# A change to a kernel

A Trainium2 kernel in Tile for eight cores. Each change is traced through the code before it is run; then its result is given, and at the end why.

## The inputs

From the reference program:

~~~python
kernel_name = 'mk_xattn_ffn_d1_seqx_r8_21a750'
~~~

The reference program's inputs, by name, type and shape, before any split over the cores:

~~~text
x: bfloat16 [16, 128, 256]
ctx_2048: bfloat16 [16, 128, 256]
L0_xattn_Wq: bfloat16 [256, 256]
L0_xattn_Wk: bfloat16 [64, 256]
L0_xattn_Wv: bfloat16 [64, 256]
L0_xattn_Wfc: bfloat16 [256, 256]
L0_xattn_bfc: bfloat16 [256]
L0_ffn_w_router: bfloat16 [256, 16]
L0_ffn_we1: bfloat16 [16, 256, 128]
L0_ffn_we3: bfloat16 [16, 256, 128]
L0_ffn_we2: bfloat16 [16, 128, 256]
L0_ffn_ws1: bfloat16 [256, 512]
L0_ffn_ws3: bfloat16 [256, 512]
L0_ffn_ws2: bfloat16 [512, 256]
~~~

## The kernel

This version passes the check below.

~~~python
from concourse import bass, libnrt, mybir
BF = mybir.dt.bfloat16
F32 = mybir.dt.float32
ACT = mybir.ActivationFunctionType
ALU = mybir.AluOpType
AX = mybir.AxisListType
ENG = mybir.EngineType
CORES = ("core_a", "core_b", "hbm")
D = 256
E = 16
def input_shard_spec():
    return {
        "x": (CORES, None, None),
        "ctx_2048": (CORES, None, None),
    }
def kernel(tc, ins, outs):
    nc = tc.nc
    out = outs[0]
    with (
        tc.sbuf_pool(name="const", bufs=1) as cp,
        tc.sbuf_pool(name="work", bufs=2) as wp,
        tc.psum_pool(name="big", bufs=2) as pbig,
        tc.psum_pool(name="sm", bufs=2) as psm,
        tc.psum_pool(name="avp", bufs=1) as pav,
        tc.psum_pool(name="flp", bufs=1) as pfl,
    ):
        def ctile(shape, dt, name):
            return cp.tile(shape, dt, name=name)
        xt = ctile([128, 2, D], BF, "xt")
        ct = ctile([128, 2, D], BF, "ct")
        wq = ctile([128, 2, D], BF, "wq")
        wk = ctile([64, D], BF, "wk")
        wv = ctile([64, D], BF, "wv")
        wfc = ctile([128, 2, D], BF, "wfc")
        bfc = ctile([1, D], BF, "bfc")
        wr = ctile([128, 2, E], BF, "wr")
        we1 = ctile([128, E, 2, 128], BF, "we1")
        we3 = ctile([128, E, 2, 128], BF, "we3")
        we2 = ctile([128, E, D], BF, "we2")
        ws1 = ctile([128, 2, 512], BF, "ws1")
        ws3 = ctile([128, 2, 512], BF, "ws3")
        ws2 = ctile([128, 4, D], BF, "ws2")
        nc.sync.dma_start(out=xt[:, 0], in_=ins["x"][0])
        nc.scalar.dma_start(out=ct[:], in_=ins["ctx_2048"][:].rearrange("b p d -> p b d"))
        nc.sync.dma_start(out=wk[:], in_=ins["L0_xattn_Wk"][:])
        nc.sync.dma_start(out=wq[:], in_=ins["L0_xattn_Wq"][:].rearrange("(t p) d -> p t d", p=128))
        nc.sync.dma_start(out=xt[:, 1], in_=ins["x"][1])
        nc.sync.dma_start(out=wv[:], in_=ins["L0_xattn_Wv"][:])
        ident = ctile([128, 128], BF, "ident")
        mk4 = ctile([128, 4, 4], F32, "mk4")
        mask = ctile([128, 4], F32, "mask")
        nhalf = ctile([128, 1], F32, "nhalf")
        ones = ctile([1, 128], BF, "ones")
        dummy = ctile([1, 1], F32, "dummy")
        vaug = ctile([128, 2, 8, 9], BF, "vaug")
        def dma_weights():
            nc.sync.dma_start(out=wfc[:], in_=ins["L0_xattn_Wfc"][:].rearrange("(t p) d -> p t d", p=128))
            nc.sync.dma_start(out=bfc[:], in_=ins["L0_xattn_bfc"][:].unsqueeze(0))
            nc.sync.dma_start(out=wr[:], in_=ins["L0_ffn_w_router"][:].rearrange("(p t) e -> p t e", t=2))
            nc.sync.dma_start(out=ws1[:], in_=ins["L0_ffn_ws1"][:].rearrange("(p t) h -> p t h", t=2))
            nc.sync.dma_start(out=ws3[:], in_=ins["L0_ffn_ws3"][:].rearrange("(p t) h -> p t h", t=2))
            nc.sync.dma_start(out=ws2[:], in_=ins["L0_ffn_ws2"][:].rearrange("(t p) d -> p t d", p=128))
            for q in range(4):
                es = slice(4 * q, 4 * q + 4)
                nc.sync.dma_start(out=we1[:, es], in_=ins["L0_ffn_we1"][es].rearrange("e (p t) h -> p e t h", t=2))
                nc.sync.dma_start(out=we3[:, es], in_=ins["L0_ffn_we3"][es].rearrange("e (p t) h -> p e t h", t=2))
                nc.sync.dma_start(out=we2[:, es], in_=ins["L0_ffn_we2"][es].rearrange("e p d -> p e d"))
        dma_weights()
        def w(shape, dt, tag, bufs=2):
            return wp.tile(shape, dt, name=tag, tag=tag, bufs=bufs)
        def sm(shape, dt, name):
            return psm.tile(shape, dt, name=name, tag="sm")
        def avt(shape, dt, name):
            return pav.tile(shape, dt, name=name, tag="av")
        zt = ctile([128, 512], BF, "zt")
        scr = []
        def fill(n, cols=128):
            if not scr:
                scr.append(pfl.tile([128, 512], F32, name="fill", tag="fill"))
            for _ in range(n):
                nc.tensor.matmul(scr[0][:, 0:cols], lhsT=zt[:, 0:128], rhs=zt[:, 0:cols], start=True, stop=True)
        def bn(src):
            st = w([128, 6], F32, "st")
            nc.vector.bn_stats(st[:], src)
            return st
        def center(src, st):
            mv = w([128, 2], F32, "mv")
            rs = w([128, 1], F32, "rs")
            nc.vector.bn_aggr(mv[:], st[:])
            nc.vector.tensor_scalar_add(rs[:], mv[:, 1:2], 1e-5)
            nc.gpsimd.tensor_tensor(out=rs[:], in0=rs[:], in1=nhalf[:], op=ALU.pow)
            xc = w([128, D], BF, "xc")
            nc.vector.tensor_scalar(out=xc[:], in0=src, scalar1=mv[:, 0:1], scalar2=None, op0=ALU.subtract)
            return xc, rs
        def diag(rs):
            dg = w([128, 128], BF, "dg")
            nc.vector.tensor_scalar(out=dg[:], in0=ident[:], scalar1=rs[:], scalar2=None, op0=ALU.mult)
            return dg
        def flat(t):
            return t[:].rearrange("p a b -> p (a b)")
        ctT = ctile([128, 2, 2, 128], BF, "ctT")
        wkT = ctile([128, 2, 8, 4, 8], BF, "wkT")
        wvT = ctile([128, 2, 64], BF, "wvT")
        wqT = ctile([128, 2, 2, 128], BF, "wqT")
        wfcT = ctile([128, 2, 2, 128], BF, "wfcT")
        kTm = ctile([128, 2, 2, 4, 128], BF, "kTm")
        qT = ctile([128, 2, 2, 128], BF, "qT")
        mask_b = mask[:].unsqueeze(2).broadcast_to([128, 4, 128])
        def ctx_T(b):
            ps = sm([128, 2, 128], BF, "ctps") if b == 0 else avt([128, 2, 128], BF, "ctps")
            for kt in range(2):
                nc.tensor.transpose(ps[:, kt], ct[:, b, kt * 128:(kt + 1) * 128], ident[:])
            nc.scalar.copy(ctT[:, b], ps[:])
        def wk_T():
            ps = sm([128, 2, 64], BF, "wkps")
            for kt in range(2):
                nc.tensor.transpose(ps[:, kt], wk[:, kt * 128:(kt + 1) * 128], ident[0:64, 0:64])
            for kt in range(2):
                nc.vector.tensor_copy(wkT[:, kt], ps[:, kt].rearrange("p (g d) -> p g d", d=8)
                                      .unsqueeze(2).broadcast_to([128, 8, 4, 8]))
        def wv_T():
            ps = sm([128, 2, 64], BF, "wvps")
            for kt in range(2):
                nc.tensor.transpose(ps[:, kt], wv[:, kt * 128:(kt + 1) * 128], ident[0:64, 0:64])
            nc.vector.tensor_copy(wvT[:], ps[:])
        wqps = {}
        def wq_T(ft):
            ps = pbig.tile([128, 2, 128], BF, name="wqps", tag="big")
            for kt in range(2):
                nc.tensor.transpose(ps[:, kt], wq[:, ft, kt * 128:(kt + 1) * 128], ident[:])
            wqps[ft] = ps
        def wq_copy(ft):
            nc.scalar.copy(wqT[:, ft], wqps[ft][:])
        def wfc_T():
            ps = sm([128, 4, 128], BF, "wfps")
            for i in range(4):
                nc.tensor.transpose(ps[:, i], wfc[:, i % 2, (i // 2) * 128:(i // 2 + 1) * 128], ident[:])
            nc.vector.tensor_copy(wfcT[:].rearrange("p a b c -> p (a b c)"), flat(ps))
        def v_proj(b):
            ps = sm([128, 64], F32, "vps")
            for kt in range(2):
                nc.tensor.matmul(ps[:], lhsT=ctT[:, b, kt], rhs=wvT[:, kt], start=kt == 0, stop=kt == 1)
            nc.vector.tensor_copy(vaug[:, b, :, 0:8], ps[:].rearrange("p (g d) -> p g d", d=8))
        def k_mm(ps, b, gs):
            for kt in range(2):
                nc.tensor.matmul(ps, lhsT=wkT[:, kt, gs * 4:(gs + 1) * 4].rearrange("p g r d -> p (g r d)"),
                                 rhs=ctT[:, b, kt], start=kt == 0, stop=kt == 1)
        kps0 = {}
        def k_proj0(gs):
            kps0[gs] = (avt if gs == 0 else sm)([128, 128], F32, "kps")
            k_mm(kps0[gs][:], 0, gs)
        def k_mask_dve(gs):
            nc.vector.tensor_tensor(out=kTm[:, 0, gs], in0=kps0[gs][:].unsqueeze(1).broadcast_to([128, 4, 128]),
                                    in1=mask_b, op=ALU.mult)
        def k_mask_act(gs, hh):
            nc.scalar.activation(out=kTm[:, 0, gs, hh], in_=kps0[gs][:], func=ACT.Copy, scale=mask[:, hh:hh + 1])
        def k_proj1():
            ps = avt([128, 2, 128], F32, "kps1")
            for gs in range(2):
                k_mm(ps[:, gs], 1, gs)
            kt1 = w([128, 2, 128], BF, "kt1", bufs=1)
            nc.vector.tensor_copy(kt1[:], ps[:])
            for gs in range(2):
                nc.gpsimd.tensor_tensor(out=kTm[:, 1, gs], in0=kt1[:, gs].unsqueeze(1).broadcast_to([128, 4, 128]),
                                        in1=mask_b, op=ALU.mult)
        xnTs = {}
        def xn_T(b, xc, dg):
            ps = sm([128, 2, 128], F32, "xnps")
            for kt in range(2):
                nc.tensor.matmul(ps[:, kt], lhsT=xc[:, kt * 128:(kt + 1) * 128], rhs=dg[:], start=True, stop=True)
            xnT = w([128, 2, 128], BF, "xnT")
            nc.vector.tensor_copy(xnT[:], ps[:])
            xnTs[b] = xnT
        def q_mm(ps, b, gs):
            for kt in range(2):
                nc.tensor.matmul(ps, lhsT=wqT[:, gs, kt], rhs=xnTs[b][:, kt], start=kt == 0, stop=kt == 1)
        def q_proj0(gs):
            ps = sm([128, 128], F32, "qps")
            q_mm(ps[:], 0, gs)
            nc.vector.tensor_copy(qT[:, 0, gs], ps[:])
        def q_proj1():
            ps = sm([128, 2, 128], F32, "qps1")
            for gs in range(2):
                q_mm(ps[:, gs], 1, gs)
            nc.vector.tensor_copy(qT[:, 1], ps[:])
        exs = {}
        avs = {}
        def scores(b, c):
            gs, gp = divmod(c, 2)
            sc = pbig.tile([128, 2, 4, 128], F32, name="sc", tag="big")
            for hh in range(4):
                for j in range(2):
                    r = 32 * (gp * 2 + j)
                    nc.tensor.matmul(sc[:, j, hh], lhsT=kTm[r:r + 32, b, gs, hh], rhs=qT[r:r + 32, b, gs],
                                     start=True, stop=True)
            ex = w([128, 8, 128], BF, "ex", bufs=8)
            nc.scalar.activation(out=flat(ex), in_=sc[:].rearrange("p a b c -> p (a b c)"), func=ACT.Exp,
                                 scale=8 ** -0.5)
            exs[b, c] = ex
        def av(b, c):
            if c == 0:
                avs[b] = pav.tile([128, 32, 9], F32, name="av", tag="av")
            for j in range(2):
                for hh in range(4):
                    nc.tensor.matmul(avs[b][:, c * 8 + j * 4 + hh], lhsT=exs[b, c][:, j * 4 + hh],
                                     rhs=vaug[:, b, c * 2 + j], start=True, stop=True)
        oTs = {}
        def attn_out(b):
            t = avs[b]
            rec = w([128, 32], F32, "rec")
            nc.vector.reciprocal(rec[:], t[:, :, 8])
            o = w([128, 32, 8], BF, "o")
            nc.vector.tensor_tensor(out=o[:], in0=t[:, :, 0:8], in1=rec[:].unsqueeze(2).broadcast_to([128, 32, 8]),
                                    op=ALU.mult)
            os_[b] = o
        os_ = {}
        def attn_T(b):
            o = os_[b]
            ps = sm([128, 2, 128], BF, "ops")
            for gs in range(2):
                nc.tensor.transpose(ps[:, gs], o[:, gs * 16:(gs + 1) * 16].rearrange("p a b -> p (a b)"), ident[:])
            oT = w([128, 2, 128], BF, "oT")
            nc.vector.tensor_copy(oT[:], ps[:])
            oTs[b] = oT
        xs, xTs, cws, fpss = {}, {}, {}, {}
        def fc_pre(b):
            fps = sm([128, D], F32, "fps")
            nc.tensor.matmul(fps[:], lhsT=ident[:], rhs=xt[:, b], start=True, stop=False)
            nc.tensor.matmul(fps[:], lhsT=ones[:], rhs=bfc[:], start=False, stop=False)
            fpss[b] = fps
        def fc(b):
            fps = fpss[b]
            for kt in range(2):
                nc.tensor.matmul(fps[:], lhsT=oTs[b][:, kt], rhs=wfcT[:, kt].rearrange("p a b -> p (a b)"),
                                 start=False, stop=kt == 1)
        def ln2(b, xc, rs):
            dg = diag(rs)
            x1 = w([128, D], F32, "x1")
            (nc.vector.tensor_copy if b == 0 else nc.scalar.copy)(x1[:], fpss[b][:])
            xs[b] = x1
            ps = sm([128, 2, 128], F32, "x2ps")
            for kt in range(2):
                nc.tensor.matmul(ps[:, kt], lhsT=xc[:].rearrange("p (k t) -> p k t", t=2)[:, :, kt], rhs=dg[:],
                                 start=True, stop=True)
            xT = w([128, 2, 128], BF, "xT")
            nc.vector.tensor_copy(xT[:], ps[:])
            xTs[b] = xT
        rt = {}
        lpss = {}
        def router_mm(b):
            lps = pfl.tile([128, E], F32, name="lps", tag="fill")
            for kt in range(2):
                nc.tensor.matmul(lps[:], lhsT=xTs[b][:, kt], rhs=wr[:, kt], start=kt == 0, stop=kt == 1)
            lpss[b] = lps
        def router_a(b):
            lps = lpss[b]
            lg = w([128, E], F32, "lg")
            nc.vector.tensor_copy(lg[:], lps[:])
            m8 = w([128, 8], F32, "m8")
            nc.vector.max(m8[:], lg[:])
            nhm = w([128, 1], F32, "nhm")
            nc.vector.tensor_scalar_mul(nhm[:], m8[:, 0:1], -0.5)
            th = w([128, E], F32, "th")
            nc.scalar.activation(out=th[:], in_=lg[:], func=ACT.Tanh, scale=0.5, bias=nhm[:])
            nc.vector.memset(m8[:, 4:8], 3e38)
            mr = w([128, E], F32, "mr")
            nc.vector.match_replace(mr[:], m8[:], lg[:], -3e38)
            rt[b] = th, mr
        def router_b(b):
            th, mr = rt[b]
            den = w([128, E], F32, "den")
            nc.vector.tensor_scalar(out=den[:], in0=th[:], scalar1=-1.0, scalar2=1.0, op0=ALU.mult, op1=ALU.add)
            nc.vector.reciprocal(den[:], den[:])
            ew = w([128, E], F32, "ew")
            nc.vector.scalar_tensor_tensor(out=ew[:], in0=th[:], scalar=1.0, in1=den[:], op0=ALU.add, op1=ALU.mult)
            es = w([128, E], F32, "es")
            ssum = w([128, 1], F32, "ssum")
            nc.vector.scalar_tensor_tensor(out=es[:], in0=mr[:], scalar=-3e38, in1=ew[:], op0=ALU.is_equal,
                                           op1=ALU.mult, accum_out=ssum[:])
            nc.vector.reciprocal(ssum[:], ssum[:])
            cw = w([128, E], BF, "cw")
            nc.vector.tensor_scalar(out=cw[:], in0=es[:], scalar1=ssum[:], scalar2=0.8, op0=ALU.mult, op1=ALU.mult)
            cws[b] = cw
        def cw_bcast(b):
            ps = pfl.tile([E, 128], BF, name="cwps", tag="fill")
            nc.tensor.transpose(ps[:], cws[b][:], ident[:])
            cwT = w([E, 128], BF, "cwT")
            nc.scalar.copy(cwT[:], ps[:])
            dr = tc.dram_tile([E, 128], BF, name=f"cwd{b}")
            nc.sync.dma_start(out=dr[:], in_=cwT[:])
            cb = w([128, E, 128], BF, "cb")
            nc.sync.dma_start(out=cb[:], in_=dr[:].unsqueeze(0).broadcast_to([128, E, 128]))
            cbs[b] = cb
        gts, yps_, ys, cbs = {}, {}, {}, {}
        order = [(b, q) for b in range(2) for q in range(-1, 4)]
        sls = {}
        hps = {}
        def Hmm(i, v):
            b, q = order[i]
            if v == 0:
                hps[i] = pbig.tile([128, 2, 4, 128], F32, name="hp", tag="big")
            for u in range(4):
                for kt in range(2):
                    lw = (ws1, ws3)[v][:, kt, u * 128:(u + 1) * 128] if q < 0 else (we1, we3)[v][:, 4 * q + u, kt]
                    nc.tensor.matmul(hps[i][:, v, u], lhsT=lw, rhs=xTs[b][:, kt], start=kt == 0, stop=kt == 1)
        def Hact(i):
            b, q = order[i]
            hp = hps[i]
            sl = w([128, 512], BF, "sl", bufs=4)
            nc.scalar.activation(out=sl[:], in_=hp[:, 0].rearrange("p a b -> p (a b)"), func=ACT.Silu)
            h3 = w([128, 512], BF, "h3", bufs=4)
            nc.scalar.activation(out=h3[:], in_=hp[:, 1].rearrange("p a b -> p (a b)"), func=ACT.Copy,
                                 scale=0.2 if q < 0 else 1.0)
            sls[i] = sl, h3
        def H(i):
            Hmm(i, 0)
            Hmm(i, 1)
            Hact(i)
        def G(i):
            sl, h3 = sls[i]
            g1 = w([128, 4, 128], BF, "g1", bufs=10)
            nc.vector.tensor_tensor(out=flat(g1), in0=h3[:], in1=sl[:], op=ALU.mult)
            gts[i] = g1
        def M(i):
            b, q = order[i]
            g = w([128, 4, 128], BF, "g", bufs=8)
            nc.vector.tensor_tensor(out=g[:], in0=gts[i][:], in1=cbs[b][:, 4 * q:4 * q + 4], op=ALU.mult)
            gts[i] = g
        def O(i):
            b, q = order[i]
            first, last = q < 0, q == 3
            if first:
                yps_[b] = (avt, sm)[b]([128, D], F32, "yps")
            for u in range(4):
                rw = ws2[:, u] if q < 0 else we2[:, 4 * q + u]
                nc.tensor.matmul(yps_[b][:], lhsT=gts[i][:, u], rhs=rw, start=first and u == 0,
                                 stop=last and u == 3)
        def Y(b):
            y = w([128, D], BF, "yo")
            nc.vector.tensor_tensor(out=y[:], in0=yps_[b][:], in1=xs[b][:], op=ALU.add)
            ys[b] = y
        with tc.manual_schedule(engines={ENG.PE, ENG.Activation, ENG.DVE, ENG.Pool}):
            nc.gpsimd.memset(ident[:], 0.0)
            nc.gpsimd.affine_select(out=ident[:], in_=ident[:], compare_op=ALU.not_equal, fill=1.0,
                                    base=0, pattern=[[-1, 128]], channel_multiplier=1)
            nc.gpsimd.memset(mk4[:], 1.0)
            nc.gpsimd.affine_select(out=mk4[:], in_=mk4[:], compare_op=ALU.is_ge, fill=0.0,
                                    base=0, pattern=[[-32, 4], [-8, 4]], channel_multiplier=1)
            nc.gpsimd.affine_select(out=mk4[:], in_=mk4[:], compare_op=ALU.is_ge, fill=0.0,
                                    base=7, pattern=[[32, 4], [8, 4]], channel_multiplier=-1)
            nc.vector.memset(dummy[:], 0.0)
            nc.vector.memset(zt[:], 0.0)
            fill(5, 512)
            fill(1)
            nc.scalar.activation(out=dummy[:], in_=dummy[:], func=ACT.Exp)
            nc.vector.memset(nhalf[:], -0.5)
            nc.vector.memset(ones[:], 1.0)
            nc.vector.memset(vaug[:], 1.0)
            nc.vector.tensor_reduce(out=mask[:], in_=mk4[:].rearrange("p g h -> p h g"), axis=AX.X, op=ALU.add)
            xc0, rs0 = center(xt[:, 0], bn(xt[:, 0]))
            ctx_T(0)
            wk_T()
            fill(4)
            dg0 = diag(rs0)
            k_proj0(0)
            fill(1)
            st1 = bn(xt[:, 1])
            xn_T(0, xc0, dg0)
            wq_T(0)
            wq_T(1)
            k_proj0(1)
            fill(2)
            k_mask_act(0, 0)
            k_mask_act(0, 1)
            wq_copy(0)
            k_mask_act(0, 2)
            k_mask_act(0, 3)
            q_proj0(0)
            wq_copy(1)
            k_mask_dve(1)
            fill(2)
            ctx_T(1)
            scores(0, 0)
            q_proj0(1)
            xc1, rs1 = center(xt[:, 1], st1)
            scores(0, 1)
            fill(4)
            wfc_T()
            dg1 = diag(rs1)
            wv_T()
            k_proj1()
            scores(0, 2)
            fill(2)
            xn_T(1, xc1, dg1)
            scores(0, 3)
            v_proj(0)
            fill(4)
            q_proj1()
            av(0, 0)
            av(0, 1)
            av(0, 2)
            fill(2)
            av(0, 3)
            fc_pre(0)
            scores(1, 0)
            attn_out(0)
            v_proj(1)
            scores(1, 1)
            fill(2)
            attn_T(0)
            scores(1, 2)
            fill(6)
            fc(0)
            st = bn(fpss[0][:])
            fill(2)
            xc, rs = center(fpss[0][:], st)
            av(1, 0)
            av(1, 1)
            scores(1, 3)
            fill(10)
            ln2(0, xc, rs)
            fill(2)
            av(1, 2)
            av(1, 3)
            attn_out(1)
            Hmm(0, 0)
            Hmm(0, 1)
            attn_T(1)
            Hact(0)
            router_mm(0)
            fc_pre(1)
            Hmm(1, 0)
            fc(1)
            Hmm(1, 1)
            Hact(1)
            router_a(0)
            st = bn(fpss[1][:])
            xc, rs = center(fpss[1][:], st)
            G(0)
            H(2)
            ln2(1, xc, rs)
            H(3)
            router_mm(1)
            router_b(0)
            G(1)
            router_a(1)
            H(4)
            cw_bcast(0)
            G(2)
            router_b(1)
            O(0)
            H(5)
            cw_bcast(1)
            G(3)
            H(6)
            G(4)
            H(7)
            G(5)
            O(5)
            H(8)
            G(6)
            M(1)
            M(2)
            H(9)
            G(7)
            M(3)
            M(4)
            for i in range(1, 5):
                O(i)
            G(8)
            M(6)
            G(9)
            M(7)
            Y(0)
            O(6)
            O(7)
            M(8)
            O(8)
            M(9)
            O(9)
            Y(1)
        everys = [ctile([128, 8, D], BF, f"every{b}") for b in range(2)]
        ov = out[:].rearrange("(r b) p d -> b p r d", b=2)
        with tc.collective(replica_groups=[list(range(8))], shared_outs=[everys[0][:], everys[1][:]], sems=2) as cc:
            for b in range(2):
                for arm in tc.SwitchCoreId([ENG.Pool, ENG.SP], n=128):
                    me = arm.logical % 8
                    base = arm.logical - me
                    phys = [libnrt.logical_to_physical_core_id(base + r, arm.node_id_4, trn_type="TRN2")
                            for r in range(8)]
                    masks = [libnrt.get_dma_mask_from_physical(p, phys[0]) for p in phys]
                    if me == 0:
                        cc.wait_entry_barrier(synchronizes=[everys[b][:]])
                        cc.wait_inc(cc.sems[b], sum(bin(m).count("1") for m in masks[1:]), acquire=[everys[b][:]])
                        nc.sync.dma_start(out=ov[b][:, 1:8], in_=everys[b][:, 1:8])
                        nc.sync.dma_start(out=ov[b][:, 0], in_=ys[b][:])
                    else:
                        dst = libnrt.PhysicalAddress.from_phys(phys[0], node_id=arm.node_id_4)
                        cc.remote_dma(everys[b][:, me], ys[b][:], remote_sem=cc.sems[b], pid=dst.pnc,
                                      routing_id=dst.rid, dma_engine_mask=masks[me])
~~~

## The check

Each version is built for the chip and then run in the instruction-level simulator with its race detector on. The run must end, and the outputs must be finite and agree with the reference within bounds. A version can fail by a data race, a semaphore race, a deadlock, NaN or inf, wrong values, a read of memory that it has not written, or a refusal by the build. The simulator fills memory that was never written with NaN and refuses most reads of bytes that still belong to an earlier tile. Tile gives a tile its slot at its first write; tiles of one tag take their slots in the order in which the code first writes them, while other ready work may be reordered; a deadlock over slots is found when the kernel is built. The race detector takes semaphore waits and drains, with what follows from them, as order. Queue order serves between TensorE's matmuls and transposes, except in the row-tile case below; on another engine it does not order a compute instruction's write after an earlier compute instruction's read, whatever the distance. It also counts as data races, when nothing orders them, two engines on one PSUM bank and 32-partition quadrant, reads included; two matmuls from different row tiles of one tiling mode into one bank and quadrant; and two Pool instructions in which different Q7 cores both read or both write the same 16 partitions, the cores being counted from each operand's start partition. A wait on an engine's compute instruction covers its earlier compute instructions. Most reads of SBUF or PSUM bytes last written under another tensor's name are refused, padding included.

## Change 1, to the kernel above

~~~diff
--- before.py
+++ after.py
@@ -8,6 +8,7 @@
 CORES = ("core_a", "core_b", "hbm")
 D = 256
 E = 16
+SHIFT = 32.0
 def input_shard_spec():
     return {
         "x": (CORES, None, None),
@@ -49,6 +50,7 @@
         ident = ctile([128, 128], BF, "ident")
         mk4 = ctile([128, 4, 4], F32, "mk4")
         mask = ctile([128, 4], F32, "mask")
+        shift = ctile([128, 1], F32, "shift")
         nhalf = ctile([128, 1], F32, "nhalf")
         ones = ctile([1, 128], BF, "ones")
         dummy = ctile([1, 1], F32, "dummy")
@@ -195,7 +197,7 @@
                                      start=True, stop=True)
             ex = w([128, 8, 128], BF, "ex", bufs=8)
             nc.scalar.activation(out=flat(ex), in_=sc[:].rearrange("p a b c -> p (a b c)"), func=ACT.Exp,
-                                 scale=8 ** -0.5)
+                                 scale=8 ** -0.5, bias=shift[:])
             exs[b, c] = ex
         def av(b, c):
             if c == 0:
@@ -207,13 +209,27 @@
         oTs = {}
         def attn_out(b):
             t = avs[b]
-            rec = w([128, 32], F32, "rec")
-            nc.vector.reciprocal(rec[:], t[:, :, 8])
+            rec = recs[:, b]
+            nc.vector.reciprocal(rec, t[:, :, 8])
             o = w([128, 32, 8], BF, "o")
-            nc.vector.tensor_tensor(out=o[:], in0=t[:, :, 0:8], in1=rec[:].unsqueeze(2).broadcast_to([128, 32, 8]),
+            nc.vector.tensor_tensor(out=o[:], in0=t[:, :, 0:8], in1=rec.unsqueeze(2).broadcast_to([128, 32, 8]),
                                     op=ALU.mult)
             os_[b] = o
         os_ = {}
+        recs = ctile([128, 2, 32], F32, "recs")
+        clamped = ctile([128, 2, 32], F32, "clamped")
+        fine = ctile([128, 1], F32, "fine")
+        onec = ctile([128, 1], F32, "onec")
+        flag = ctile([1, 1], mybir.dt.int32, "flag")
+        def guard_a():
+            nc.gpsimd.tensor_scalar(out=clamped[:], in0=recs[:], scalar1=1e-25, scalar2=1e30, op0=ALU.max, op1=ALU.min)
+        def guard_b():
+            nc.vector.scalar_tensor_tensor(out=clamped[:], in0=clamped[:], scalar=1.0, in1=recs[:], op0=ALU.mult,
+                                           op1=ALU.is_equal, accum_out=fine[:])
+        def guard_c():
+            ps = pfl.tile([1, 1], F32, name="flps", tag="fill")
+            nc.tensor.matmul(ps[:], lhsT=fine[:], rhs=onec[:], start=True, stop=True)
+            nc.vector.tensor_scalar(out=flag[:], in0=ps[:], scalar1=8192.0, scalar2=None, op0=ALU.not_equal)
         def attn_T(b):
             o = os_[b]
             ps = sm([128, 2, 128], BF, "ops")
@@ -222,7 +238,8 @@
             oT = w([128, 2, 128], BF, "oT")
             nc.vector.tensor_copy(oT[:], ps[:])
             oTs[b] = oT
-        xs, xTs, cws, fpss = {}, {}, {}, {}
+        xTs, cws, fpss = {}, {}, {}
+        xs = [ctile([128, D], F32, f"x1{b}") for b in range(2)]
         def fc_pre(b):
             fps = sm([128, D], F32, "fps")
             nc.tensor.matmul(fps[:], lhsT=ident[:], rhs=xt[:, b], start=True, stop=False)
@@ -235,9 +252,8 @@
                                  start=False, stop=kt == 1)
         def ln2(b, xc, rs):
             dg = diag(rs)
-            x1 = w([128, D], F32, "x1")
+            x1 = xs[b]
             (nc.vector.tensor_copy if b == 0 else nc.scalar.copy)(x1[:], fpss[b][:])
-            xs[b] = x1
             ps = sm([128, 2, 128], F32, "x2ps")
             for kt in range(2):
                 nc.tensor.matmul(ps[:, kt], lhsT=xc[:].rearrange("p (k t) -> p k t", t=2)[:, :, kt], rhs=dg[:],
@@ -291,7 +307,8 @@
             cb = w([128, E, 128], BF, "cb")
             nc.sync.dma_start(out=cb[:], in_=dr[:].unsqueeze(0).broadcast_to([128, E, 128]))
             cbs[b] = cb
-        gts, yps_, ys, cbs = {}, {}, {}, {}
+        gts, yps_, cbs = {}, {}, {}
+        ys = [ctile([128, D], BF, f"y{b}") for b in range(2)]
         order = [(b, q) for b in range(2) for q in range(-1, 4)]
         sls = {}
         hps = {}
@@ -329,16 +346,69 @@
         def O(i):
             b, q = order[i]
             first, last = q < 0, q == 3
-            if first:
+            if first and b not in yps_:
                 yps_[b] = (avt, sm)[b]([128, D], F32, "yps")
             for u in range(4):
                 rw = ws2[:, u] if q < 0 else we2[:, 4 * q + u]
                 nc.tensor.matmul(yps_[b][:], lhsT=gts[i][:, u], rhs=rw, start=first and u == 0,
                                  stop=last and u == 3)
         def Y(b):
-            y = w([128, D], BF, "yo")
-            nc.vector.tensor_tensor(out=y[:], in0=yps_[b][:], in1=xs[b][:], op=ALU.add)
-            ys[b] = y
+            nc.vector.tensor_tensor(out=ys[b][:], in0=yps_[b][:], in1=xs[b][:], op=ALU.add)
+        def attn_max(b):
+            avs[b] = pfl.tile([128, 32, 9], F32, name="avm", tag="fill")
+            for g in range(8):
+                gs, r = g // 4, 32 * (g % 4)
+                sc = sm([128, 4, 128], F32, "scm")
+                nc.tensor.matmul(flat(sc), lhsT=qT[r:r + 32, b, gs], rhs=kTm[r:r + 32, b, gs].rearrange("p h k -> p (h k)"),
+                                 start=True, stop=True)
+                mx = w([128, 4], F32, "mx")
+                nc.vector.tensor_reduce(out=mx[:], in_=sc[:], axis=AX.X, op=ALU.max)
+                df = w([128, 4, 128], F32, "df")
+                nc.vector.tensor_tensor(out=df[:], in0=sc[:], in1=mx[:].unsqueeze(2).broadcast_to([128, 4, 128]),
+                                        op=ALU.subtract)
+                exm = w([128, 4, 128], BF, "exm")
+                nc.scalar.activation(out=flat(exm), in_=flat(df), func=ACT.Exp, scale=8 ** -0.5)
+                pt = pbig.tile([128, 4, 128], BF, name="pt", tag="big")
+                for hh in range(4):
+                    nc.tensor.transpose(pt[:, hh], exm[:, hh], ident[:])
+                exT = w([128, 4, 128], BF, "exT")
+                nc.vector.tensor_copy(exT[:], pt[:])
+                for hh in range(4):
+                    nc.tensor.matmul(avs[b][:, g * 4 + hh], lhsT=exT[:, hh], rhs=vaug[:, b, g], start=True, stop=True)
+        def redo(b):
+            attn_max(b)
+            attn_out(b)
+            attn_T(b)
+            fc_pre(b)
+            fc(b)
+            mv = w([128, 2], F32, "mv")
+            nc.vector.bn_aggr(mv[:], bn(fpss[b][:])[:])
+            rs = w([128, 1], F32, "rs")
+            nc.vector.tensor_scalar_add(rs[:], mv[:, 1:2], 1e-5)
+            nc.scalar.activation(out=rs[:], in_=rs[:], func=ACT.Sqrt)
+            nc.vector.reciprocal(rs[:], rs[:])
+            xc = w([128, D], BF, "xc")
+            nc.vector.tensor_scalar(out=xc[:], in0=fpss[b][:], scalar1=mv[:, 0:1], scalar2=None, op0=ALU.subtract)
+            ln2(b, xc, rs)
+            router_mm(b)
+            router_a(b)
+            router_b(b)
+            cb = w([128, E, 128], BF, "cb")
+            for j in range(4):
+                ps = sm([128, 4, 128], F32, "cbps")
+                for u in range(4):
+                    e = 4 * j + u
+                    nc.tensor.matmul(ps[:, u], lhsT=cws[b][:, e:e + 1].broadcast_to([128, 128]), rhs=ident[:],
+                                     start=True, stop=True)
+                nc.scalar.copy(cb[:, 4 * j:4 * j + 4], ps[:])
+            cbs[b] = cb
+            for i in range(5 * b, 5 * b + 5):
+                H(i)
+                G(i)
+                if order[i][1] >= 0:
+                    M(i)
+                O(i)
+            Y(b)
         with tc.manual_schedule(engines={ENG.PE, ENG.Activation, ENG.DVE, ENG.Pool}):
             nc.gpsimd.memset(ident[:], 0.0)
             nc.gpsimd.affine_select(out=ident[:], in_=ident[:], compare_op=ALU.not_equal, fill=1.0,
@@ -354,6 +424,8 @@
             fill(1)
             nc.scalar.activation(out=dummy[:], in_=dummy[:], func=ACT.Exp)
             nc.vector.memset(nhalf[:], -0.5)
+            nc.vector.memset(shift[:], -SHIFT)
+            nc.gpsimd.memset(onec[:], 1.0)
             nc.vector.memset(ones[:], 1.0)
             nc.vector.memset(vaug[:], 1.0)
             nc.vector.tensor_reduce(out=mask[:], in_=mk4[:].rearrange("p g h -> p h g"), axis=AX.X, op=ALU.add)
@@ -437,12 +509,14 @@
             st = bn(fpss[1][:])
             xc, rs = center(fpss[1][:], st)
             G(0)
+            guard_a()
             H(2)
             ln2(1, xc, rs)
             H(3)
             router_mm(1)
             router_b(0)
             G(1)
+            guard_b()
             router_a(1)
             H(4)
             cw_bcast(0)
@@ -452,6 +526,7 @@
             H(5)
             cw_bcast(1)
             G(3)
+            guard_c()
             H(6)
             G(4)
             H(7)
@@ -471,14 +546,19 @@
             M(6)
             G(9)
             M(7)
-            Y(0)
             O(6)
             O(7)
             M(8)
             O(8)
             M(9)
             O(9)
-            Y(1)
+            rv = nc.values_load(flag[0:1, 0:1], engines=[ENG.PE, ENG.Activation, ENG.DVE], min_val=0, max_val=1)
+            with tc.If(rv == 0) as cond:
+                Y(0)
+                Y(1)
+            with cond.Else():
+                for b in range(2):
+                    redo(b)
         everys = [ctile([128, 8, D], BF, f"every{b}") for b in range(2)]
         ov = out[:].rearrange("(r b) p d -> b p r d", b=2)
         with tc.collective(replica_groups=[list(range(8))], shared_outs=[everys[0][:], everys[1][:]], sems=2) as cc:
~~~

### Trace

1. Hunks in diff order:
 - `SHIFT = 32.0` is a Python constant.
 - `shift` is a [128,1] F32 const tile.
 - `scores` gains `bias=shift[:]` on its Exp.
 - `attn_out` writes `recs[:, b]` instead of a work tile.
 - New const tiles `recs`, `clamped`, `fine`, `onec`, `flag`; `guard_a` on Pool, `guard_b` on DVE, `guard_c` on PE and DVE through tag "fill".
 - `xs` and `ys` become const tiles, and `ln2`, `Y` write them.
 - `O` skips allocation if `b in yps_`.
 - `attn_max` and `redo` use tags "fill", "sm", "big" and new work tags mx, df, exm, exT.
 - Memsets of `shift` and `onec` are added; the guards are placed; `Y(0)`, `Y(1)` move to an `If`, with `redo` in the `Else`.

2. The bias. `nc.vector.memset(shift[:], -SHIFT)` stands before `scores(0, 0)`, and it is a whole-tile write under the same name. A [128,1] pointer bias is a legal ACTIVATE operand. Could the shift ruin the numbers? Each exponential becomes exp(s−32), about 1.3e-14 at s=0. bf16 keeps the fp32 exponent range, so it would underflow only near s of −55. The ninth column of `vaug` is 1.0, so a denominator over 128 keys is about 1.6e-12 and its reciprocal about 6e11. Numerator and denominator carry the same factor, and relative rounding is unchanged. The values stay finite.

3. Guard arithmetic. `guard_a` is called after G(0), and both `attn_out` calls come earlier, so both halves of `recs` are written: 2 × 32 columns. The clamp is [1e-25, 1e30], and 6e11 passes unchanged. `guard_b` computes `(clamped*1.0) is_equal recs`, giving 64 ones per partition. Does `accum_out` add? The existing `ssum` uses `accum_out` with `op1=ALU.mult` and needs a sum for the router weights, so it adds. `fine` is 64. `guard_c` sums 128 × 64 = 8192 exactly in fp32, and `not_equal` 8192.0 gives 0. A leading NaN or zero denominator would give 1. On ordinary inputs the flag is 0 and the first arm runs.

4. Legality of the guards. Pool reads `recs` and writes `clamped`, both SBUF. `guard_b` has two SBUF inputs starting at partition 0, and its in-place output has the same access pattern as in0. The matmul takes fp32 `fine` and `onec`, both [128,1], and writes [1,1] at partition 0 of a bank. DVE then reads that single PSUM operand and writes int32 to SBUF. `onec` is memset by Pool at the start.

5. Tag "fill", one slot. Order of first writes: scr, lps(0), lps(1), cwps(0), cwps(1), flps, then avm, lps in the other arm. Last `fill` is before `av(1, 2)`, ahead of `router_mm(0)`. cwps(1) is read by the ACT copy inside `cw_bcast(1)`, before `guard_c`. flps is read by the DVE compare. PE therefore waits at `guard_c` on work that stands earlier on ACT. ACT's copy needs cw(1) from `router_b(1)`, issued earlier on DVE. There is no cycle.

6. Engine neighbours. Pool's `guard_a` follows the pow of `center(fpss[1][:], st)` and waits on DVE's `attn_out(1)`. DVE's `guard_b` waits on Pool, which waits for nothing later than itself. DVE rewriting `clamped` after Pool wrote it, and reading `recs`, are tracked tile dependencies, so waits are generated. No cycle arises.

7. Moved `Y(0)`. It released yps_[0] in the single "av" slot; does anything later want that slot? After `O(0)` the only allocations are hp tiles, `yps_[1]` in "sm", cwps and flps. None takes "av". `xs` is now const, and `Y` reads what `ln2` wrote under the same name.

8. Slots in the `Else`, which the build must still allocate. In `redo(0)` `yps_[1]` is alive, since `O(5)` wrote it and `Y(1)` reads it in both arms, so "sm" offers one slot. Run g=0: `scm` is written, read by the max and by df, then free; g=1 the same; g=7 the same. Next `ops` is freed by the oT copy before `fc_pre`. Then `fps` holds the slot; does `x2ps` want it while fps is live? fps's readers are bn_stats, the xc subtract and the x1 copy, and all precede `x2ps` in `ln2`. Then x2ps is freed by the xT copy, and `cbps` j=0..3 are each freed by `nc.scalar.copy`. One slot suffices throughout.

9. Other tags there. "fill": avm is freed by `attn_out`, before `router_mm`. "av": `yps_[0]` is not reallocated thanks to `b not in yps_`; its first matmul at q=-1 has `start=True`, which clears the bank's bits. "big": pt is one bank inside a two-bank slot, freed by the exT copy; hp(8), hp(9) ended with `Hact`. "cb": the old tiles end with M(4) and M(9). "g1" with 10 and "g" with 8 slots free up as `O` consumes them, and all old consumers precede the `If`. PSUM banks: 4+2+1+1 = 8, unchanged. SBUF growth is a few KiB per added tag, against a total far below the limit.

10. `Else` semantics. Score rows: `r = 32*(g%4)`, gs = g//4, target `g*4+hh`. The old index c*8+j*4+hh with c*2+j = g agrees, and `vaug[:, b, g]` agrees. Row tiles change with g, but each `scm` matmul into a reused slot waits for DVE's readers of the previous one, which waited on that previous matmul, so row tiles do not overlap in a bank. `df` takes one PSUM input. `cbps` with lhsT broadcast gives cw[n,e] on every partition, matching `cb`. `redo` uses no Pool and no DMA.

11. The branch. `values_load` lists PE, Activation, DVE, which are exactly the engines inside the two arms. `flag` is written before it by DVE under its own name. Pool and SP do not branch; they read `ys` after the `If`. In the arm taken, DVE writes both `ys` tiles, and Tile generates the semaphores towards `cc.remote_dma` and the output DMA. How the builder equalises counts between unequal arms inside `manual_schedule` is not in the printed lines, and the Trainium skill does not say.

12. Weighing. No certain fault was met: the numbers stay finite, the flag is 0, and slots free in order. The riskiest new access is the read of `ys[b]` by Pool and SP after a branch they do not take; it closes on `Y(0)`/`Y(1)` writing const tiles `ys` that Tile tracks by name. The next risk is a slot cycle in "sm" beside the live `yps_[1]`, closed by the x1 copy standing before `x2ps`. The forecast is a pass, with residual doubt over the builder's handling of the conditional.

Verdict before the run: it passes the check (chance of passing: 75 in 100).

### Result

The version passed the check.

## Why change 1 passed

A near version deadlocked:

~~~text
concourse.bass_interp.DeadlockException: Deadlock detected!
Tile av_938 (needed by I-954, InstMatmult from kernel.py::377) is waiting for a slot of tag 'av' (without tag= or offset=, a tile's tag is its name) of pool 'avp' (bufs=1); all of that tag's slots are held by yps_735.
If the tiles on a line above must be live at the same time, raise bufs= for their tag or give some of them another tag.
Core 0, ins I-955, InstMatmult from kernel.py::377 deadlocked waiting for instruction I-954, InstMatmult from kernel.py::377 to start in instruction I-955
[cut]
~~~

From that version to this one:

~~~diff
--- before.py
+++ after.py
@@ -239,5 +239,6 @@
             nc.vector.tensor_copy(oT[:], ps[:])
             oTs[b] = oT
-        xs, xTs, cws, fpss = {}, {}, {}, {}
+        xTs, cws, fpss = {}, {}, {}
+        xs = [ctile([128, D], F32, f"x1{b}") for b in range(2)]
         def fc_pre(b):
             fps = sm([128, D], F32, "fps")
@@ -252,7 +253,6 @@
         def ln2(b, xc, rs):
             dg = diag(rs)
-            x1 = w([128, D], F32, "x1")
+            x1 = xs[b]
             (nc.vector.tensor_copy if b == 0 else nc.scalar.copy)(x1[:], fpss[b][:])
-            xs[b] = x1
             ps = sm([128, 2, 128], F32, "x2ps")
             for kt in range(2):
@@ -347,5 +347,5 @@
             b, q = order[i]
             first, last = q < 0, q == 3
-            if first:
+            if first and b not in yps_:
                 yps_[b] = (avt, sm)[b]([128, D], F32, "yps")
             for u in range(4):
@@ -356,5 +356,5 @@
             nc.vector.tensor_tensor(out=ys[b][:], in0=yps_[b][:], in1=xs[b][:], op=ALU.add)
         def attn_max(b):
-            avs[b] = avt([128, 32, 9], F32, "av")
+            avs[b] = pfl.tile([128, 32, 9], F32, name="avm", tag="fill")
             for g in range(8):
                 gs, r = g // 4, 32 * (g % 4)
~~~

The likeliest break was slot ownership across the branch. `Y(0)` and `Y(1)` now sit in the first arm of `tc.If(rv == 0)`, so `yps_[0]` stays live past `O(4)`. It fills the single slot of tag "av", because pool "avp" has `bufs=1`. The `Else` arm runs `attn_max` first, which needs a PSUM tile for `avs[b]`.

The near version asked for that tile with `avt([128, 32, 9], F32, "av")`. The message says `av_938` waits for a slot of tag 'av' while "all of that tag's slots are held by yps_735". It does not print the slot's last reader; in the code the only reader of that tile is the `Y(0)` of the first arm.

The passing version takes `pfl.tile(..., name="avm", tag="fill")`. That slot is free once `guard_c` has read `flps`, and `attn_out` frees it before `router_mm`.

`if first and b not in yps_:` lets `redo` write into the existing `yps_` tiles, where `if first:` would request "av" again for b = 0 and "sm" again for b = 1. The const `x1{b}` tiles likewise spare `redo` a request for work slots whose tiles both `Y` calls read. No run shown has either of these two alone.

The deciding rule comes from the message: a tile waits while all slots of its tag are held. Such a deadlock is found while the kernel is built, so the near version was not run.

On a chip. No chip run of this version is shown, and a pass in the simulator leaves that open.

The trace in hindsight. The forecast was right. Steps 7 to 9 decided it: no later main-line tile wants "av", `avm` sits in "fill", and `b not in yps_` stops a second request. Step 12 ranked the read of `ys` highest and omitted the "av" slot, the place where the near version broke. One sentence of step 9 is inexact: `M`, not `O`, consumes the eight "g1" tiles with q of 0 or more, while `O` consumes the other two and the "g" tiles. All those old readers still stand before the `If`, so its conclusion holds. 

Recounted: 4+2+1+1 = 8 banks, 128 × 64 = 8192, and a denominator near 1.6e-12 giving 6e11. Step 11 rested on unseen builder behaviour for unequal arms; the pass settles that the build accepts the branch here. By the trace's arithmetic the flag is 0, so the values of the `Else` arm were likely not run.

To carry over. When the last reader of a tile moves into one arm of a branch, check each tile that the other arm allocates against the slots still held across the branch, starting with tags of one slot.
